# A change to a kernel

A Trainium2 kernel in Tile for eight cores. Each change is traced through the code before it is run; then its result is given, and at the end why.

## The kernel

This version passes the check below.

~~~python
import numpy as np
import ml_dtypes
import concourse.bass as bass
from concourse import mybir
from concourse.libnrt import get_dma_mask_from_physical, logical_to_physical_core_id, PhysicalAddress
BF = mybir.dt.bfloat16
F32 = mybir.dt.float32
I32 = mybir.dt.int32
ALU = mybir.AluOpType
ACTF = mybir.ActivationFunctionType
AX = mybir.AxisListType
ET = mybir.EngineType
P = 128
S = 1024
D = 512
NT = 8
H = 8
HD = 16
VW = 17
LMIN, LMAX = 1e-30, 1e28
EPS = 1e-5
def input_shard_spec():
    g = ("core_b", "hbm")
    return {
        "L0_attn_x": ("core_a", None, None),
        "L0_attn_wq": (None, g),
        "L0_attn_wk": (None, g),
        "L0_attn_wv": (None, g),
    }
def _tables():
    inv = (1.0 / 10000.0 ** (np.arange(0, HD, 2).astype(np.float32) / HD)).astype(np.float32)
    f = np.outer(np.arange(S), inv).astype(np.float32)
    c, s = np.cos(f), np.sin(f)
    cc = np.repeat(c, 2, axis=1)
    ss = np.stack([-s, s], axis=-1).reshape(S, HD)
    kap = -np.sqrt(2.0 * np.log(np.arange(S) + 1.0))[:, None]
    tab = np.concatenate([cc, ss, kap], axis=1).astype(np.float32)
    return np.ascontiguousarray(tab.reshape(NT, P, 33).transpose(1, 0, 2))
def _target(arm, r):
    node = arm.node_id_4
    phys = logical_to_physical_core_id(arm.logical - arm.logical % 8 + r, node)
    pa = PhysicalAddress.from_phys(phys, node_id=node)
    return pa, get_dma_mask_from_physical(int(arm) % 128, phys)
def _split(mask, n):
    bits = [b for b in range(16) if mask >> b & 1]
    per = len(bits) // n
    return [sum(1 << b for b in bits[i * per:(i + 1) * per]) for i in range(n)]
def kernel(tc, ins, outs):
    nc = tc.nc
    x = ins["L0_attn_x"]
    out = outs[0]
    wq, wk, wv, wo = (ins["L0_attn_" + n] for n in ("wq", "wk", "wv", "wo"))
    Wb, bb, Wr = ins["L0_ffn_W_base"], ins["L0_ffn_b_base"], ins["L0_ffn_W_router"]
    As, Bs = ins["L0_ffn_A_stack"], ins["L0_ffn_B_stack"]
    tabd = nc.inline_tensor(_tables(), name="rope_tab")
    EX = [(0, 512, 128), (512, 512, 128)]
    from contextlib import ExitStack
    with ExitStack() as es:
        cst = es.enter_context(tc.sbuf_pool(name="cst", bufs=1))
        wk_p = es.enter_context(tc.sbuf_pool(name="work", bufs=3))
        pp = es.enter_context(tc.sbuf_pool(name="pp", bufs=4))
        ps_s = es.enter_context(tc.psum_pool(name="ps_s", bufs=2))
        ps_o = es.enter_context(tc.psum_pool(name="ps_o", bufs=1))
        ps_m = es.enter_context(tc.psum_pool(name="ps_m", bufs=3))
        NE = len(EX)
        land = [[cst.tile([P, 8, 256], BF, name=f"land{e}{h}") for h in range(2)] for e in range(NE)]
        recv = [cst.tile([P, 4, EX[e][2]], BF, name=f"recv{e}") for e in range(NE)]
        flag = cst.tile([P, 2], BF, name="flag")
        flags = cst.tile([P, 8, 2], BF, name="flags")
        lall = cst.tile([P, NT, H], F32, name="lall")
        bad = cst.tile([1, 1], I32, name="bad")
        comm = {}
        def collective(extra=0):
            outs_ = [t[:] for u in land for t in u] + [t[:] for t in recv] + ([flags[:]] if extra else [])
            return tc.collective(replica_groups=[list(range(8))], sems=3 * NE + extra, shared_outs=outs_)
        first = ExitStack()
        comm["cc"] = first.enter_context(collective(1))
        nc.scalar.preload_act_table_set("natural_log_exp_and_others")
        xt = cst.tile([P, NT, D], BF, name="xt")
        xv = x[0].rearrange("(n p) d -> p n d", p=P)
        wqk = cst.tile([P, 4, 256], BF, name="wqk")
        wvt = cst.tile([P, 4, 128], BF, name="wvt")
        tab = cst.tile([P, NT, 33], F32, name="tab")
        nc.sync.dma_start(out=xt[:, 0, :], in_=xv[:, 0, :])
        nc.scalar.dma_start(out=wqk[:, :, 128:256], in_=wk.rearrange("(k p) n -> p k n", p=P))
        nc.sync.dma_start(out=xt[:, 1, :], in_=xv[:, 1, :])
        nc.scalar.dma_start(out=wqk[:, :, 0:128], in_=wq.rearrange("(k p) n -> p k n", p=P))
        nc.sync.dma_start(out=tab[:], in_=tabd[:])
        nc.scalar.dma_start(out=wvt[:], in_=wv.rearrange("(k p) n -> p k n", p=P))
        for a in (2, 4, 6):
            nc.sync.dma_start(out=xt[:, a:a + 2, :], in_=xv[:, a:a + 2, :])
        g = nc.sync.partition_id() % 4
        xown = []
        for e, (q0, nq, T) in enumerate(EX):
            t = cst.tile([T, D], BF, name=f"xown{e}")
            nc.sync.dma_start(out=t[:], in_=x[0, bass.ds(g * T + q0, T), :])
            xown.append(t)
        wo_sb = cst.tile([P, 4, D], BF, name="wo_sb")
        nc.sync.dma_start(out=wo_sb[:], in_=wo.rearrange("(k p) n -> p k n", p=P))
        wb_l = cst.tile([P, 4, D], BF, name="wb_l")
        nc.sync.dma_start(out=wb_l[:], in_=Wb.rearrange("(k p) n -> p k n", p=P))
        ar_l = cst.tile([P, D], BF, name="ar_l")
        nc.sync.dma_start(out=ar_l[:], in_=As.rearrange("e r d -> (e r) d"))
        wr_l = cst.tile([8, D], BF, name="wr_l")
        nc.sync.dma_start(out=wr_l[:], in_=Wr[:, :])
        b_l = cst.tile([P, 4, H, 16], BF, name="b_l")
        for ot in range(4):
            nc.sync.dma_start(out=b_l[:, ot], in_=Bs[:, ot * P:(ot + 1) * P, :].rearrange("e o r -> o e r"))
        bias = cst.tile([P, D], BF, name="bias")
        nc.sync.dma_start(out=bias[:], in_=bb[:].partition_broadcast(P))
        ident = cst.tile([P, P], BF, name="ident")
        nc.gpsimd.memset(ident[:], 1.0)
        nc.gpsimd.affine_select(out=ident[:], in_=ident[:], pattern=[[1, P]], compare_op=ALU.is_equal,
                                fill=0.0, base=0, channel_multiplier=-1)
        ones = cst.tile([P, P], BF, name="ones")
        nc.vector.memset(ones[:], 1.0)
        zer = cst.tile([P, D], BF, name="zer")
        nc.vector.memset(zer[:], 0.0)
        epsb = cst.tile([P, 1], F32, name="epsb")
        nc.vector.memset(epsb[:], EPS)
        tinyb = cst.tile([P, 1], F32, name="tinyb")
        nc.vector.memset(tinyb[:], 1e-30)
        qk = [cst.tile([P, 16, 32], BF, name=f"qk{i}") for i in range(3)]
        for i in range(3):
            nc.gpsimd.memset(qk[i][:].rearrange("p a b -> p (a b)").bitcast(F32), 0.0)
            nc.gpsimd.memset(qk[i][:, 8:16, 16:17], 1.0)
        vsb = cst.tile([P, NT, H, VW], BF, name="vsb")
        nc.gpsimd.memset(vsb[:, :, :, 16:17], 1.0)
        KT = [cst.tile([P, S], BF, name=f"KT{h}") for h in range(2)]
        QM = [[cst.tile([P, 4, P], BF, name=f"QM{i}{h}") for h in range(2)] for i in range(3)]
        for q in QM:
            for t in q:
                nc.gpsimd.memset(t[:].rearrange("p c d -> p (c d)").bitcast(F32), 0.0)
        at = [cst.tile([P, EX[e][1]], BF, name=f"at{e}") for e in range(NE)]
        mv = cst.tile([P, NT, 2], F32, name="mv")
        rs = cst.tile([P, NT], F32, name="rs")
        krs = cst.tile([P, H], F32, name="krs")
        def rstd(out_ap, var_ap, n):
            ln = wk_p.tile([P, 8], F32, name="ln")
            w = out_ap.shape[-1]
            nc.scalar.activation(ln[0:n, 0:w], var_ap, ACTF.Ln, bias=epsb[0:n])
            nc.scalar.activation(out_ap, ln[0:n, 0:w], ACTF.Exp, scale=-0.5)
        wsq = cst.tile([P, 4, P], BF, name="wsq")
        kr2 = cst.tile([P, H], F32, name="kr2")
        def krms0():
            nc.scalar.activation(wsq[:], wqk[:, :, 128:256], ACTF.Square)
        def krms1():
            psw = ps_m.tile([P, D], F32, name="ps")
            for k in range(4):
                nc.tensor.matmul(psw[:, 0:128], lhsT=ones[:], rhs=wsq[:, k, :], start=(k == 0), stop=(k == 3))
            nc.vector.tensor_reduce(kr2[:], psw[:, 0:128].rearrange("p (h d) -> p h d", h=H), axis=AX.X, op=ALU.add)
            ln = wk_p.tile([P, 8], F32, name="ln")
            nc.scalar.activation(ln[:], kr2[:], ACTF.Ln, scale=1.0 / 12.77 ** 2, bias=tinyb[:])
            nc.scalar.activation(krs[:], ln[:], ACTF.Exp, scale=0.5)
        tiles = [dict() for _ in range(NT)]
        def A(i):
            st = wk_p.tile([P, 6], F32, name="st")
            nc.vector.bn_stats(st[:], xt[:, i, :])
            nc.vector.bn_aggr(mv[:, i, :], st[:])
            xc = wk_p.tile([P, D], BF, name="xc", bufs=4)
            nc.vector.tensor_scalar(xc[:], xt[:, i, :], mv[:, i, 0:1], None, op0=ALU.subtract)
            tiles[i]["xc"] = xc
        def RS(a, b):
            rstd(rs[:, a:b], mv[:, a:b, 1], P)
        def T(i):
            src = tiles[i]["xc"][:]
            if i < 2:
                pt = ps_s.tile([P, 2, 8, P], BF, name="s")[:, 0, 0:4, :]
            else:
                pt = ps_m.tile([P, 4, P], BF, name="ps")[:]
            for k in range(4):
                nc.tensor.transpose(pt[:, k, :], src[:, k * P:(k + 1) * P], ident[:])
            xT = wk_p.tile([P, 4, P], BF, name="xT", bufs=4)
            if i < 4:
                nc.scalar.activation(xT[:], pt, ACTF.Copy)
            else:
                nc.vector.tensor_copy(xT[:], pt)
            tiles[i]["xT"] = xT
        def RT(i):
            tr = wk_p.tile([P, 32], F32, name="tr")
            nc.gpsimd.tensor_scalar(tr[:], tab[:, i, 0:32], rs[:, i:i + 1], 0.0, op0=ALU.mult, op1=ALU.add)
            tiles[i]["tr"] = tr
        def JP(i, half=None):
            if half in (None, 0):
                tiles[i]["pj"] = ps_m.tile([P, 384], F32, name="ps")
            pj, xT = tiles[i]["pj"], tiles[i]["xT"]
            for w, c0, c1 in ((wqk, 0, 256), (wvt, 256, 384))[slice(None) if half is None else slice(half, half + 1)]:
                for k in range(4):
                    nc.tensor.matmul(pj[:, c0:c1], lhsT=xT[:, k, :], rhs=w[:, k, :], start=(k == 0),
                                     stop=(k == 3), skip_group_check=True)
        def JR(i):
            pj = tiles[i]["pj"]
            tr = tiles[i]["tr"]
            a = wk_p.tile([P, 16, HD], F32, name="ra")
            b = wk_p.tile([P, 16, HD], F32, name="rb")
            src = pj[:, 0:256].rearrange("p (h d) -> p h d", h=16)
            nc.vector.tensor_tensor(a[:], src, tr[:, 0:16].unsqueeze(1).to_broadcast([P, 16, HD]), op=ALU.mult)
            s4 = pj[:, 0:256].rearrange("p (h d t) -> p h d t", h=16, t=2)
            b4 = b[:].rearrange("p h (d t) -> p h d t", t=2)
            sn = tr[:, 16:32].rearrange("p (d t) -> p d t", t=2)
            for t in range(2):
                nc.vector.tensor_tensor(b4[:, :, :, t], s4[:, :, :, 1 - t],
                                        sn[:, :, t].unsqueeze(1).to_broadcast([P, 16, 8]), op=ALU.mult)
            q = qk[i % 3]
            add = nc.gpsimd if i in (1, 2, 3) else nc.vector
            add.tensor_tensor(q[:, :, 0:16], a[:], b[:], op=ALU.add)
            if i >= 4:
                V(i)
        def V(i):
            pj = tiles[i]["pj"]
            vs = pj[:, 256:384].rearrange("p (h d) -> p h d", h=H)
            r = rs[:, i:i + 1]
            if i < 4:
                nc.scalar.activation(vsb[:, i, :, 0:16], vs, ACTF.Copy, scale=r)
            else:
                nc.vector.tensor_scalar(vsb[:, i, :, 0:16], vs, r, None, op0=ALU.mult)
        def L(i):
            q = qk[i % 3]
            l1 = wk_p.tile([P, H], F32, name="l1")
            nc.vector.tensor_reduce(l1[:], q[:, 0:8, 0:16], axis=AX.X, op=ALU.add, apply_absolute_value=True)
            nc.vector.scalar_tensor_tensor(q[:, 0:8, 16], l1[:], tab[:, i, 32:33], krs[:], op0=ALU.mult, op1=ALU.mult)
        def U(i):
            q = qk[i % 3][:].rearrange("p a b -> p (a b)")
            for hh in range(2):
                pq = ps_m.tile([P, 2, P], BF, name="ps")
                for z in range(2):
                    c0 = (2 * z + hh) * P
                    nc.tensor.transpose(pq[:, z, :], q[:, c0:c0 + P], ident[:])
                if hh and i < 4:
                    def cp(o_, i_):
                        nc.scalar.activation(o_, i_, ACTF.Copy)
                else:
                    cp = nc.vector.tensor_copy
                cp(KT[hh][:, i * P:(i + 1) * P], pq[:, 1, :])
                for r in range(4):
                    pr = slice(32 * r, 32 * r + 32)
                    cp(QM[i % 3][hh][pr, r, :], pq[pr, 0, :])
        def jorder(t):
            return list(range(t + 1)) if t < 4 else [t] + list(range(t))
        blocks = [(t, j) for t in range(NT) for j in jorder(t)]
        pts = {}
        otile = {}
        o2 = ps_o.tile([P, 2, H, VW], F32, name="o")
        def QK(n):
            t, j = blocks[n]
            s = ps_s.tile([P, 2, 4, P], F32, name="s")
            for hh in range(2):
                nc.tensor.matmul(s[:, hh], lhsT=KT[hh][:, j * P:(j + 1) * P],
                                 rhs=QM[t % 3][hh][:].rearrange("p a q -> p (a q)"),
                                 start=True, stop=True)
            p = pp.tile([P, 8, P], BF, name="p")
            nc.scalar.activation(p[:], s[:].rearrange("p a b q -> p (a b) q"), ACTF.Exp, scale=0.25)
            if j == t:
                for hh in range(2):
                    sl = p[:, 4 * hh:4 * hh + 4]
                    nc.gpsimd.affine_select(out=sl, in_=sl, pattern=[[0, 4], [1, P]], compare_op=ALU.is_ge,
                                            fill=0.0, base=0, channel_multiplier=-1)
            pts[n] = p
        def PV(n):
            t, j = blocks[n]
            if j == jorder(t)[0]:
                otile[t] = o2[:, t % 2]
            o, p = otile[t], pts.pop(n)
            for h in range(H):
                nc.tensor.matmul(o[:, h, :], lhsT=p[:, h, :], rhs=vsb[:, j, h, :],
                                 start=(j == jorder(t)[0] and h == 0), stop=(j == jorder(t)[-1]), skip_group_check=True)
            if j == jorder(t)[-1]:
                finish(t)
        def finish(t):
            o = otile.pop(t)
            li = lall[:, t, :]
            nc.vector.reciprocal(li, o[:, :, 16])
            on = wk_p.tile([P, H, HD], BF, name="on")
            nc.vector.tensor_tensor(on[:], o[:, :, 0:16], li.unsqueeze(2).to_broadcast([P, H, HD]), op=ALU.mult)
            tiles[t]["on"] = on
        def OT(t):
            pt = ps_m.tile([P, P], BF, name="ps")
            nc.tensor.transpose(pt[:], tiles[t]["on"][:].rearrange("p h d -> p (h d)"), ident[:])
            e = t // 4
            off = t * P - EX[e][0]
            nc.vector.tensor_copy(at[e][:, off:off + P], pt[:])
        def flag_send():
            g0 = wk_p.tile([P, NT * H], F32, name="g0")
            g1 = wk_p.tile([P, NT * H], F32, name="g1")
            la = lall[:].rearrange("p t h -> p (t h)")
            cnt = wk_p.tile([P, 1], F32, name="cnt")
            nc.vector.tensor_scalar(g0[:], la, LMIN, None, op0=ALU.is_ge)
            nc.vector.scalar_tensor_tensor(g1[:], la, LMAX, g0[:], op0=ALU.is_le, op1=ALU.mult, accum_out=cnt[:])
            nc.vector.tensor_copy(flag[:], cnt[:].to_broadcast([P, 2]))
            cc = comm["cc"]
            sem = cc.sems[3 * NE]
            inc = cc.remote_dma_broadcast_einops(flags[:], flag[:], remote_sem=sem, repeat="R p f -> S p R f")
            cc.wait_inc(sem, inc, acquire=[flags[:]])
        def flag_sum():
            cnt = wk_p.tile([P, 1], F32, name="cnt")
            nc.vector.tensor_reduce(cnt[:], flags[:, :, 0], axis=AX.X, op=ALU.add)
            cb = wk_p.tile([P, 1], BF, name="cb")
            nc.vector.tensor_copy(cb[:], cnt[:])
            pc = ps_m.tile([P, 1], F32, name="ps")
            nc.tensor.matmul(pc[0:1, :], lhsT=cb[:], rhs=ones[:, 0:1], start=True, stop=True)
            nc.vector.tensor_scalar(bad[:], pc[0:1, :], float(8 * P * NT * H), None, op0=ALU.is_lt)
        def exchange(e):
            cc = comm["cc"]
            T = EX[e][2]
            for arm in tc.SwitchCoreId([ET.Pool], n=512):
                r = arm.logical % 8
                base, me = r - r % 4, r % 4
                ts = []
                for d, m in zip(range(4), _split(0xFFFF, 4)):
                    pa, mask = _target(arm, base + d)
                    assert mask == 0xFFFF
                    ts.append(bass.RemoteDMATransfer(
                        dma_engine_mask=m, srcs=[at[e][:, d * T:(d + 1) * T]],
                        dsts=[bass.Dst(recv[e][:, me, :], rid=pa.rid, pnc=pa.pnc, write_sem=cc.sems[e].sem)],
                        alu_op=0))
                cc.remote_dma_fused(ts)
            cc.wait_inc(cc.sems[e], 16, acquire=[recv[e][:]])
        yo = [[cst.tile([EX[e][2], 256], BF, name=f"yo{e}{h}") for h in range(2)] for e in range(NE)]
        WT = cst.tile([P, 4, D], BF, name="WT")
        AT = cst.tile([P, 4, 136], BF, name="AT")
        B2 = cst.tile([P, D], BF, name="B2")
        def prep():
            for k in range(4):
                pt = ps_m.tile([P, 4, P], BF, name="ps")
                for ot in range(4):
                    nc.tensor.transpose(pt[:, ot, :], wb_l[:, ot, k * P:(k + 1) * P], ident[:])
                nc.vector.tensor_copy(WT[:, k, :], pt[:].rearrange("p a b -> p (a b)"))
                yield
            pt = ps_m.tile([P, 4, 136], BF, name="ps")
            for k in range(4):
                nc.tensor.transpose(pt[:, k, 0:128], ar_l[:, k * P:(k + 1) * P], ident[:])
                nc.tensor.transpose(pt[:, k, 128:136], wr_l[:, k * P:(k + 1) * P], ident[0:8, 0:8])
            nc.vector.tensor_copy(AT[:], pt[:])
            yield
            pt = ps_m.tile([P, 4, P], BF, name="ps")
            for ot in range(4):
                nc.tensor.transpose(pt[:, ot, :], b_l[:, ot].rearrange("p e r -> p (e r)"), ident[:])
            nc.vector.tensor_scalar(B2[:], pt[:].rearrange("p a b -> p (a b)"), 2.0, None, op0=ALU.mult)
            yield
        def epilogue(e):
            T = EX[e][2]
            R = recv[e]
            y = ps_m.tile([P, D], F32, name="ps")
            nc.tensor.matmul(y[0:T, :], lhsT=ident[0:T, 0:T], rhs=xown[e][:], start=True, stop=False)
            for s in range(4):
                nc.tensor.matmul(y[0:T, :], lhsT=R[:, s, :], rhs=wo_sb[:, s, :], start=False, stop=(s == 3))
                if s == 1:
                    yield
            st = wk_p.tile([P, 6], F32, name="st")
            mv2 = wk_p.tile([P, 2], F32, name="mv2")
            rs2 = wk_p.tile([P, 1], F32, name="rs2")
            nc.vector.bn_stats(st[0:T], y[0:T, :])
            nc.vector.bn_aggr(mv2[0:T], st[0:T])
            x1c = wk_p.tile([P, D], BF, name="x1c", bufs=2)
            nc.vector.tensor_scalar(x1c[0:T], y[0:T, :], mv2[0:T, 0:1], None, op0=ALU.subtract)
            yield
            yield
            pt = ps_m.tile([P, 4, T], BF, name="ps")
            for k in range(4):
                nc.tensor.transpose(pt[:, k, :], x1c[0:T, k * P:(k + 1) * P], ident[0:T, 0:T])
            x1T = wk_p.tile([P, 4, T], BF, name="x1T", bufs=2)
            nc.vector.tensor_copy(x1T[:], pt[:])
            rstd(rs2[0:T], mv2[0:T, 1:2], T)
            x1b = wk_p.tile([P, D], F32, name="x1b", bufs=2)
            nc.vector.tensor_tensor(x1b[0:T], y[0:T, :], bias[0:T], op=ALU.add)
            yield
            gg = ps_m.tile([P, 136], F32, name="ps")
            for k in range(4):
                nc.tensor.matmul(gg[0:T], lhsT=x1T[:, k, :], rhs=AT[:, k, :], start=(k == 0), stop=(k == 3))
            m8 = wk_p.tile([P, 8], F32, name="m8")
            lg = gg[0:T, 128:136]
            nc.vector.max(out=m8[0:T], in_=lg)
            nb = wk_p.tile([P, 1], F32, name="nb")
            nc.vector.tensor_scalar(nb[0:T], m8[0:T, 0:1], rs2[0:T], -1.0, op0=ALU.mult, op1=ALU.mult)
            ex = wk_p.tile([P, 8], F32, name="ex")
            nc.scalar.activation(ex[0:T], lg, ACTF.Exp, bias=nb[0:T], scale=rs2[0:T])
            em = wk_p.tile([P, 8], F32, name="em")
            sm = wk_p.tile([P, 1], F32, name="sm")
            nc.vector.scalar_tensor_tensor(em[0:T], lg, m8[0:T, 1:2], ex[0:T], op0=ALU.is_ge, op1=ALU.mult,
                                           accum_out=sm[0:T])
            nc.vector.reciprocal(sm[0:T], sm[0:T])
            hm = wk_p.tile([P, 8, 16], BF, name="hm")
            nc.vector.scalar_tensor_tensor(hm[0:T], gg[0:T, 0:128].rearrange("p (e r) -> p e r", e=8), sm[0:T],
                                           em[0:T].unsqueeze(2).to_broadcast([T, 8, 16]),
                                           op0=ALU.mult, op1=ALU.mult)
            f = ps_m.tile([P, D], F32, name="ps")
            for k in range(4):
                nc.tensor.matmul(f[0:T], lhsT=x1T[:, k, :], rhs=WT[:, k, :], start=(k == 0), stop=False,
                                 skip_group_check=True)
                if k == 1:
                    yield
            yield
            ph = ps_m.tile([P, P], BF, name="ps")
            nc.tensor.transpose(ph[:, 0:T], hm[0:T].rearrange("p e r -> p (e r)"), ident[0:T, 0:T])
            hT = wk_p.tile([P, P], BF, name="hT")
            nc.vector.tensor_copy(hT[:, 0:T], ph[:, 0:T])
            yield
            nc.tensor.matmul(f[0:T], lhsT=hT[:, 0:T], rhs=B2[:], start=False, stop=True, skip_group_check=True)
            for hf in range(2):
                cs = slice(256 * hf, 256 * hf + 256)
                nc.vector.scalar_tensor_tensor(yo[e][hf][:], f[0:T, cs], rs2[0:T], x1b[0:T, cs],
                                               op0=ALU.mult, op1=ALU.add)
                gather(e, hf)
        def gather(e, hf):
            q0, nq, T = EX[e]
            cc = comm["cc"]
            sem = cc.sems[NE + 2 * e + hf]
            L = land[e][hf]
            cs = slice(256 * hf, 256 * hf + 256)
            for arm in tc.SwitchCoreId([ET.Pool, ET.SP], n=512):
                r = arm.logical % 8
                pa, mask = _target(arm, 0)
                cc.remote_dma(L[:, r, :], yo[e][hf][:], remote_sem=sem, pid=pa.pnc, routing_id=pa.rid,
                              dma_engine_mask=mask)
                if r == 0:
                    cc.wait_inc(sem, 4 * 16 + 4 * 8, acquire=[L[:]])
                    for b in range(2):
                        ov = out[b, q0:q0 + nq, cs].rearrange("(g p) d -> p g d", p=P)
                        nc.sync.dma_start(out=ov, in_=L[:, 4 * b:4 * b + 4, :])
        def chain(*gs):
            for gen in gs:
                yield from gen
        from collections import deque
        N = len(blocks)
        pend = deque()
        def pv_ready(n):
            while pend:
                m = pend[0]
                t, j = blocks[m]
                lag = 3 if j == t else 2
                if n is not None and n - m < lag:
                    break
                pend.popleft()
                PV(m)
                if j == jorder(t)[-1]:
                    fin.append((n if n is not None else N, t))
        fin = []
        def fill(k):
            w = ps_m.tile([P, D], F32, name="ps")
            for _ in range(k):
                nc.tensor.matmul(w[:], lhsT=zer[:, 0:P], rhs=zer[:], start=True, stop=True)
        def stats(i, rsb=None):
            A(i)
            if rsb:
                RS(*rsb)
                for k in range(*rsb):
                    RT(k)
        def slot(f, *a):
            return lambda: f(*a)
        def X(a, b):
            for i in range(a, b):
                A(i)
            RS(a, b)
            for i in range(a, b):
                RT(i)
        def LU(i):
            L(i)
            U(i)
        plan = {
            6: [slot(RS, 4, 6), slot(RT, 4), slot(RT, 5), slot(JP, 4), slot(JR, 4), slot(A, 6), slot(A, 7)],
            7: [slot(L, 4)],
            8: [slot(U, 4), slot(T, 5)],
            9: [slot(JP, 5), slot(JR, 5)],
            10: [slot(L, 5), slot(RS, 6, 8), slot(RT, 6), slot(RT, 7)],
            11: [slot(U, 5)],
            12: [slot(T, 6)],
            13: [slot(JP, 6), slot(JR, 6)],
            14: [slot(L, 6)],
            15: [slot(U, 6)],
            17: [slot(T, 7)],
            18: [slot(JP, 7), slot(JR, 7)],
            19: [slot(L, 7)],
            20: [slot(U, 7)],
        }
        PREP = {16, 21, 22, 23, 24, 25}
        ALL = {ET.PE, ET.Activation, ET.DVE, ET.Pool}
        bg = prep()
        eps = deque()
        def step(n):
            QK(n)
            pend.append(n)
            pv_ready(n)
            while fin and fin[0][0] < n:
                _, ft = fin.pop(0)
                OT(ft)
                if ft == 3:
                    exchange(0)
                    eps.append((27, epilogue(0)))
            for f in plan.get(n, ()):
                f()
            if n in PREP:
                next(bg, None)
            if eps and eps[0][0] <= n:
                if next(eps[0][1], "end") == "end":
                    eps.popleft()
        with tc.manual_schedule(engines=ALL):
            fill(7)
            X(0, 1)
            krms0()
            T(0)
            A(1)
            RS(1, 2)
            RT(1)
            T(1)
            krms1()
            JP(0)
            JP(1)
            JR(0)
            V(0)
            L(0)
            JR(1)
            fill(2)
            U(0)
            A(2)
            V(1)
            fill(1)
            step(0)
            L(1)
            T(2)
            RS(2, 3)
            RT(2)
            U(1)
            A(3)
            JP(2)
            JR(2)
            V(2)
            T(3)
            RS(3, 4)
            RT(3)
            step(1)
            step(2)
            JP(3)
            L(2)
            U(2)
            JR(3)
            V(3)
            A(4)
            step(3)
            L(3)
            step(4)
            U(3)
            A(5)
            step(5)
            T(4)
        with tc.manual_schedule(engines={ET.Activation}):
            for n in range(6, N):
                step(n)
        with tc.manual_schedule(engines=ALL):
            pv_ready(None)
            for _, ft in fin:
                OT(ft)
            exchange(1)
            flag_send()
            for gen in [g for _, g in eps]:
                for _ in gen:
                    pass
            fill(5)
            for i, _ in enumerate(epilogue(1)):
                if i == 1:
                    fill(7)
                elif i in (3, 6, 7):
                    fill(2)
                if i == 6:
                    flag_sum()
        first.close()
        def redo(t):
            A(t)
            RS(t, t + 1)
            RT(t)
            T(t)
            JP(t)
            JR(t)
            if t < 4:
                V(t)
            nc.vector.memset(qk[t % 3][:, 0:8, 16:17], 0.0)
            U(t)
            n = (t + 1) * P
            o = otile[t] = o2[:, t % 2]
            for hh in range(2):
                for r in range(4):
                    s = ps_s.tile([P, S], F32, name="s")
                    for c in range(0, n, 512):
                        w = min(512, n - c)
                        nc.tensor.matmul(s[:, c:c + w], lhsT=QM[t % 3][hh][:, r, :], rhs=KT[hh][:, c:c + w],
                                         start=True, stop=True)
                    sc = wk_p.tile([P, S], F32, name="sc")
                    nc.vector.tensor_copy(sc[:, 0:n], s[:, 0:n])
                    nc.gpsimd.affine_select(out=sc[:, n - P:n], in_=sc[:, n - P:n], pattern=[[-1, P]],
                                            compare_op=ALU.is_ge, fill=-3.0e38, base=0, channel_multiplier=1)
                    mx = wk_p.tile([P, 1], F32, name="mx")
                    nc.vector.tensor_reduce(mx[:], sc[:, 0:n], axis=AX.X, op=ALU.max)
                    nc.vector.tensor_scalar(mx[:], mx[:], -0.25, None, op0=ALU.mult)
                    p = pp.tile([P, S], BF, name="p")
                    nc.scalar.activation(p[:, 0:n], sc[:, 0:n], ACTF.Exp, bias=mx[:], scale=0.25)
                    pt = ps_m.tile([P, NT, P], BF, name="ps")
                    for j in range(t + 1):
                        nc.tensor.transpose(pt[:, j, :], p[:, j * P:(j + 1) * P], ident[:])
                    pT = wk_p.tile([P, NT, P], BF, name="pT")
                    nc.vector.tensor_copy(pT[:, 0:t + 1], pt[:, 0:t + 1])
                    h = 4 * hh + r
                    for j in range(t + 1):
                        nc.tensor.matmul(o[:, h, :], lhsT=pT[:, j, :], rhs=vsb[:, j, h, :],
                                         start=(h == 0 and j == 0), stop=(j == t), skip_group_check=True)
            finish(t)
            OT(t)
        rv = nc.values_load(bad[0:1, 0:1], min_val=0, max_val=1)
        with tc.If(rv > 0):
            for t in range(NT):
                redo(t)
            with collective() as comm["cc"]:
                for e in range(NE):
                    exchange(e)
                    for _ in epilogue(e):
                        pass
~~~

## The check

Each version is built for the chip and then run in the instruction-level simulator with its race detector on. The run must end, and the outputs must be finite and agree with the reference within bounds. A version can fail by a data race, a semaphore race, a deadlock, NaN or inf, wrong values, a read of memory that it has not written, or a refusal by the build. The simulator fills memory that was never written with NaN and refuses most reads of bytes that still belong to an earlier tile. Tile gives a tile its slot at its first write; tiles of one tag take their slots in the order in which the code first writes them, while other ready work may be reordered; a deadlock over slots is found when the kernel is built. The race detector takes semaphore waits and drains, with what follows from them, as order. Queue order serves between TensorE's matmuls and transposes, except in the row-tile case below; on another engine it does not order a compute instruction's write after an earlier compute instruction's read, whatever the distance. It also counts as data races, when nothing orders them, two engines on one PSUM bank and 32-partition quadrant, reads included; two matmuls from different row tiles of one tiling mode into one bank and quadrant; and two Pool instructions in which different Q7 cores both read or both write the same 16 partitions, the cores being counted from each operand's start partition. A wait on an engine's compute instruction covers its earlier compute instructions. Most reads of SBUF or PSUM bytes last written under another tensor's name are refused, padding included.

## Change 1, to the kernel above

~~~diff
--- before.py
+++ after.py
@@ -83,10 +83,11 @@
         tab = cst.tile([P, NT, 33], F32, name="tab")
         nc.sync.dma_start(out=xt[:, 0, :], in_=xv[:, 0, :])
         nc.scalar.dma_start(out=wqk[:, :, 128:256], in_=wk.rearrange("(k p) n -> p k n", p=P))
+        nc.scalar.dma_start(out=wqk[:, :, 0:128], in_=wq.rearrange("(k p) n -> p k n", p=P))
+        nc.sync.dma_start(out=tab[:, 0:2], in_=tabd[:, 0:2])
         nc.sync.dma_start(out=xt[:, 1, :], in_=xv[:, 1, :])
-        nc.scalar.dma_start(out=wqk[:, :, 0:128], in_=wq.rearrange("(k p) n -> p k n", p=P))
-        nc.sync.dma_start(out=tab[:], in_=tabd[:])
         nc.scalar.dma_start(out=wvt[:], in_=wv.rearrange("(k p) n -> p k n", p=P))
+        nc.sync.dma_start(out=tab[:, 2:NT], in_=tabd[:, 2:NT])
         for a in (2, 4, 6):
             nc.sync.dma_start(out=xt[:, a:a + 2, :], in_=xv[:, a:a + 2, :])
         g = nc.sync.partition_id() % 4
@@ -140,18 +141,27 @@
             w = out_ap.shape[-1]
             nc.scalar.activation(ln[0:n, 0:w], var_ap, ACTF.Ln, bias=epsb[0:n])
             nc.scalar.activation(out_ap, ln[0:n, 0:w], ACTF.Exp, scale=-0.5)
-        wsq = cst.tile([P, 4, P], BF, name="wsq")
-        kr2 = cst.tile([P, H], F32, name="kr2")
-        def krms0():
-            nc.scalar.activation(wsq[:], wqk[:, :, 128:256], ACTF.Square)
-        def krms1():
+        wsq = cst.tile([P, 2, 256], BF, name="wsq")
+        qk2 = cst.tile([P, 16], F32, name="nrm2")
+        aug = cst.tile([P, NT, H], BF, name="aug")
+        def scale0(c):
+            cs = slice(128 * c, 128 * c + 128)
+            nc.gpsimd.tensor_tensor(wsq[:, :, cs], wqk[:, 0:2, cs], wqk[:, 0:2, cs], op=ALU.mult)
+        def scale1():
             psw = ps_m.tile([P, D], F32, name="ps")
-            for k in range(4):
-                nc.tensor.matmul(psw[:, 0:128], lhsT=ones[:], rhs=wsq[:, k, :], start=(k == 0), stop=(k == 3))
-            nc.vector.tensor_reduce(kr2[:], psw[:, 0:128].rearrange("p (h d) -> p h d", h=H), axis=AX.X, op=ALU.add)
+            for k in range(2):
+                nc.tensor.matmul(psw[:, 0:256], lhsT=ones[:], rhs=wsq[:, k, :], start=(k == 0), stop=(k == 1))
+            nc.vector.tensor_reduce(qk2[:], psw[:, 0:256].rearrange("p (h d) -> p h d", d=HD), axis=AX.X, op=ALU.add)
+            pr = wk_p.tile([P, H], F32, name="pr")
+            nc.vector.tensor_tensor(pr[:], qk2[:, 0:8], qk2[:, 8:16], op=ALU.mult)
             ln = wk_p.tile([P, 8], F32, name="ln")
-            nc.scalar.activation(ln[:], kr2[:], ACTF.Ln, scale=1.0 / 12.77 ** 2, bias=tinyb[:])
+            nc.scalar.activation(ln[:], pr[:], ACTF.Ln, scale=0.25, bias=tinyb[:])
             nc.scalar.activation(krs[:], ln[:], ACTF.Exp, scale=0.5)
+        def scale2():
+            nc.vector.tensor_tensor(aug[:], tab[:, :, 32:33].to_broadcast([P, NT, H]),
+                                    krs[:].unsqueeze(1).to_broadcast([P, NT, H]), op=ALU.mult)
+        def L(i):
+            nc.gpsimd.tensor_copy(qk[i % 3][:, 0:8, 16], aug[:, i, :])
         tiles = [dict() for _ in range(NT)]
         def A(i):
             st = wk_p.tile([P, 6], F32, name="st")
@@ -183,10 +193,13 @@
         def JP(i, half=None):
             if half in (None, 0):
                 tiles[i]["pj"] = ps_m.tile([P, 384], F32, name="ps")
-            pj, xT = tiles[i]["pj"], tiles[i]["xT"]
+                tiles[i]["pv"] = tiles[i]["pj"]
+            else:
+                tiles[i]["pv"] = ps_m.tile([P, 384], F32, name="ps")
+            xT = tiles[i]["xT"]
             for w, c0, c1 in ((wqk, 0, 256), (wvt, 256, 384))[slice(None) if half is None else slice(half, half + 1)]:
                 for k in range(4):
-                    nc.tensor.matmul(pj[:, c0:c1], lhsT=xT[:, k, :], rhs=w[:, k, :], start=(k == 0),
+                    nc.tensor.matmul(tiles[i]["pv" if c0 else "pj"][:, c0:c1], lhsT=xT[:, k, :], rhs=w[:, k, :], start=(k == 0),
                                      stop=(k == 3), skip_group_check=True)
         def JR(i):
             pj = tiles[i]["pj"]
@@ -202,23 +215,18 @@
                 nc.vector.tensor_tensor(b4[:, :, :, t], s4[:, :, :, 1 - t],
                                         sn[:, :, t].unsqueeze(1).to_broadcast([P, 16, 8]), op=ALU.mult)
             q = qk[i % 3]
-            add = nc.gpsimd if i in (1, 2, 3) else nc.vector
+            add = nc.gpsimd if i > 0 else nc.vector
             add.tensor_tensor(q[:, :, 0:16], a[:], b[:], op=ALU.add)
             if i >= 4:
                 V(i)
         def V(i):
-            pj = tiles[i]["pj"]
-            vs = pj[:, 256:384].rearrange("p (h d) -> p h d", h=H)
+            vs = tiles[i]["pv"]
+            vs = vs[:, 256:384].rearrange("p (h d) -> p h d", h=H)
             r = rs[:, i:i + 1]
             if i < 4:
                 nc.scalar.activation(vsb[:, i, :, 0:16], vs, ACTF.Copy, scale=r)
             else:
                 nc.vector.tensor_scalar(vsb[:, i, :, 0:16], vs, r, None, op0=ALU.mult)
-        def L(i):
-            q = qk[i % 3]
-            l1 = wk_p.tile([P, H], F32, name="l1")
-            nc.vector.tensor_reduce(l1[:], q[:, 0:8, 0:16], axis=AX.X, op=ALU.add, apply_absolute_value=True)
-            nc.vector.scalar_tensor_tensor(q[:, 0:8, 16], l1[:], tab[:, i, 32:33], krs[:], op0=ALU.mult, op1=ALU.mult)
         def U(i):
             q = qk[i % 3][:].rearrange("p a b -> p (a b)")
             for hh in range(2):
@@ -496,47 +504,50 @@
         with tc.manual_schedule(engines=ALL):
             fill(7)
             X(0, 1)
-            krms0()
             T(0)
+            scale0(1)
+            scale0(0)
             A(1)
+            JP(0, 0)
             RS(1, 2)
+            T(1)
+            scale1()
             RT(1)
-            T(1)
-            krms1()
-            JP(0)
-            JP(1)
             JR(0)
-            V(0)
+            scale2()
             L(0)
-            JR(1)
+            L(1)
+            L(2)
+            JP(1, 0)
             fill(2)
             U(0)
+            JR(1)
             A(2)
-            V(1)
-            fill(1)
+            JP(0, 1)
+            V(0)
             step(0)
-            L(1)
-            T(2)
             RS(2, 3)
             RT(2)
+            T(2)
+            JP(1, 1)
+            V(1)
             U(1)
-            A(3)
             JP(2)
             JR(2)
+            A(3)
+            step(1)
+            step(2)
             V(2)
-            T(3)
             RS(3, 4)
             RT(3)
-            step(1)
-            step(2)
+            T(3)
+            U(2)
             JP(3)
-            L(2)
-            U(2)
             JR(3)
-            V(3)
             A(4)
             step(3)
             L(3)
+            V(3)
             step(4)
             U(3)
             A(5)
@@ -572,7 +583,7 @@
             JR(t)
             if t < 4:
                 V(t)
-            nc.vector.memset(qk[t % 3][:, 0:8, 16:17], 0.0)
+            nc.gpsimd.memset(qk[t % 3][:, 0:8, 16:17], 0.0)
             U(t)
             n = (t + 1) * P
             o = otile[t] = o2[:, t % 2]
~~~

### Trace

1. Hunks in the diff's order.
 - Loads: the `wq` load moves ahead on the scalar queue. `tab` is loaded in two parts, `[:, 0:2]` and `[:, 2:NT]`.
 - `krms0/krms1/kr2` go. `wsq` becomes `[P, 2, 256]`; `qk2 [P,16]`, `aug [P,8,8]` BF and work tile `pr` are new; `scale0/1/2` and a new `L` appear (Pool, PE, DVE, ACT; ps tag "ps").
 - `JP` gets a second PSUM tile, `pv`, for half 1.
 - `JR` adds on Pool for every i > 0. `V` reads `pv`. The old `L` and its tag l1 go.
 - The opening schedule is reordered, with split `JP(0,·)` and `JP(1,·)`.
 - `redo`'s memset of column 16 moves to Pool.

2. Loads. Is every byte of `tab` written before use? `tabd[:, 0:2]` and `tabd[:, 2:NT]` together cover rows 0..7 of shape [128,8,33]. `RT(0)` and `RT(1)` need only the first part. `scale2` reads `tab[:, :, 32:33]` for all eight rows, so it depends on both DMAs under the same tensor name. Tile tracks both writers. Nothing is left unwritten.

3. `scale0(1)`, then `scale0(0)`, write columns 128:256 and 0:128 of `wsq[:, 0:2]`. Both inputs are `wqk[:, 0:2, cs]` in SBUF, so Pool touches no PSUM. All operands start at partition 0, so each Q7 core keeps to its own 16 partitions. `scale1` reads `wsq[:, k, :]` for k = 0, 1, that is 2 × 256 columns, all written. The output `psw[:, 0:256]` takes 1024 bytes of one bank. The view `(h d)` with d = 16 gives 16 sums, matching `qk2 [P,16]`. `pr` multiplies q heads 0:8 by k heads 8:16, both SBUF.

4. Is the new scale right? Two of four row groups are summed, so each sum estimates half of the full squared norm. The full product is 4·q2·k2. The score deviation is |q||k|/4, whose square is 4·q2·k2/16 = 0.25·q2·k2. That is `scale=0.25` inside Ln, then `Exp, scale=0.5`. The old 12.77 is 4 × 3.19, with 3.19 the ratio of l1 to l2 for 16 normal values, so both forms aim at the same size. The shift multiplies key column 16, which is 1.0, so it is constant over the keys of a row and cancels in the softmax, bf16 rounding included. The remaining risk is range: the shift no longer follows each row's own |q|. `flag_send` tests 1/l against `LMIN, LMAX` and `redo` handles failures. The weights' size is not printed.

5. `aug`: `tab[:, :, 32:33].to_broadcast([P, NT, H])` times `krs[:].unsqueeze(1)` fills [P,8,8]. `L(i)` copies `aug[:, i, :]`, eight elements, to `qk[i % 3][:, 0:8, 16]`, also eight. Both are SBUF and BF, legal on Pool. `L` is called for 0, 1, 2, 3 and, in the plan, for 4 to 7.

6. Does an early `L` clobber a column still needed? `L(0..2)` go to three different `qk` tiles. `L(3)` writes `qk[0]` after `U(0)`; `L(4)` at step 7 writes `qk[1]` after `U(1)`; `L(5)` at 10 writes `qk[2]` after `U(2)`. The last, `L(7)` at 19, writes `qk[1]` after `U(4)` at 8. `JR` writes columns 0:16 only, so both parts survive until `U(i)`. PE's reads in `U` come before the writes and Tile adds the cross-engine waits. Pool never reads `qk`, so no Pool write follows a Pool read there. The earlier whole-tile memsets are Pool writes on the same cores' partitions.

7. `JP` and `V`. With half 0, `pv` = `pj`; with half 1, `pv` is a new tile. With None, both weight groups go to `pj`, as before. `"pv" if c0 else "pj"` sends c0 = 256 to `pv`. `V` reads 256:384, the written columns; `JR` reads 0:256. Each split tile has its own bank, and its first matmul has start. In `redo`, `JP(t)` resets both keys.

8. Slots of tag "ps" (three), in code order: fill w, pj0, psw, pj1, w2, pq, pq, pv0, pt2, pv1, pq, pq, pj2. w needs no reader, so pj1 takes its slot. w2 takes that of pj0 (freed by `JR(0)`) or psw (freed by the reduce); both precede on DVE. `U(0)`'s two pq take the other slot and w2's. While pj1 is held, two slots turn over. pv0 needs a pq copied or `JR(1)` done; neither needs PE work behind `JP(0, 1)`. pt2 and pv1 are freed by ACT's `T(2)` copy and `V(1)`. pj2 is held to `V(2)`; steps 1 and 2 ask for no "ps" slot. pj3 is held across step 3, which does PV(0) and PV(1) but no `OT`; `V(3)` then frees it before step 4's `OT(0)`. Every wait is on earlier work.

9. Cross-engine cycle in the forced order? Pool: RT(0), scale0 twice, RT(1), L(0..2), JR(1)'s add, step 0's select. L(0) needs DVE's `scale2`, which needs ACT's `krs`, which needs DVE's `pr` and PE's psw. On DVE, `scale1`'s reduce, `JR(0)` and `scale2` come in that order; on ACT, `T(1)`'s copy precedes the Ln. PE has T(1), then scale1's matmuls, which wait on Pool's scale0, ahead of everything in doubt. No loop closes.

10. Reads against writes in attention. Block 1 is (1,0), and `U(1)` precedes `step(1)`; block 3 is t = 2, and `U(2)` precedes `step(3)`; block 6 is t = 3, and `U(3)` follows step 4. PV(0) runs at step 3 after `V(0)`, PV(2) at step 5 after `V(1)`, PV(5) at step 8 after `V(2)`, PV(9) at step 12 after `V(3)`.

11. Work tiles. xT has four buffers: xT0 is used up to `JP(0, 1)`, and its slot is next wanted by T(4). tr has three: `RT(3)` takes tr0 after `JR(0)`. `pr` replaces `l1` in size and `aug` adds 128 bytes, so space hardly moves.

12. `redo`: the Pool memset follows `JR(t)`'s add on other columns and precedes `U(t)`'s PE read. Tile orders that. `krms0`, `krms1` and `kr2` have no remaining users.

13. Forecast: no certain fault is found. The riskiest new access is the early `L(0..2)` together with the split `pv` tiles; `nc.gpsimd.tensor_copy(qk[i % 3][:, 0:8, 16], aug[:, i, :])` writes only column 16 of separate tiles, and slot order holds. What stays open is range for unusually large weights, guarded by `redo`. A pass is expected.

Verdict before the run: it passes the check (chance of passing: 83 in 100).

### Result

The version passed the check.

## Why change 1 passed

A near version deadlocked:

~~~text
concourse.bass_interp.DeadlockException: Deadlock detected!
Tile qk2_203 (needed by I-265, InstTensorReduce from kernel.py::154) is waiting for a slot of tag 'qk2' (without tag= or offset=, a tile's tag is its name) of pool 'cst' (bufs=1); all of that tag's slots are held by qk2_174.
Tile ps_288 (needed by I-289, InstMatmult from kernel.py::449) is waiting for a slot of tag 'ps' (without tag= or offset=, a tile's tag is its name) of pool 'ps_m' (bufs=3); all of that tag's slots are held by ps_247, ps_262, ps_283.
If the tiles on a line above must be live at the same time, raise bufs= for their tag or give some of them another tag.
[cut]
~~~

From that version to this one:

~~~diff
--- before.py
+++ after.py
@@ -143,5 +143,5 @@
             nc.scalar.activation(out_ap, ln[0:n, 0:w], ACTF.Exp, scale=-0.5)
         wsq = cst.tile([P, 2, 256], BF, name="wsq")
-        qk2 = cst.tile([P, 16], F32, name="qk2")
+        qk2 = cst.tile([P, 16], F32, name="nrm2")
         aug = cst.tile([P, NT, H], BF, name="aug")
         def scale0(c):
~~~

The easiest place to break was the name of the new statistics tile. `qk = [cst.tile([P, 16, 32], BF, name=f"qk{i}") for i in range(3)]` already makes a tile named qk2 in `cst`, a pool with `bufs=1`. By the message, a tile without `tag=` or `offset=` takes its name as its tag, so a second tile named qk2 would share one slot with `qk[2]`. The line that keeps it right is `qk2 = cst.tile([P, 16], F32, name="nrm2")`: a tag of its own, whatever the Python variable is called.

The near version differs only in `name="qk2"` there. Its message says qk2_203, needed by the InstTensorReduce I-265, waits for a slot held by qk2_174. The reduce is likely `nc.vector.tensor_reduce(qk2[:], ...)` in `scale1`, and the holder likely the bf16 `qk[2]`, first written by its memset. That holder cannot be released: `L(2)` still has to write it from `aug`, which needs `krs`, which needs this very reduce, and `U(2)` and later users follow. The matmul I-289 waiting for a "ps" slot is likely the knock-on: psw stays unread, and `JR(0)`, which would free pj0, comes after the reduce in the forced order on DVE. Tile found the cycle at build time.

On a chip. No chip run of this version is shown, and a pass in the simulator leaves that open.

The trace in hindsight. The forecast was right. One detail of step 1 is false, without effect on the result: the `wq` load does not move ahead on the scalar queue, whose order is wk, wq, wv before and after; it only moves in the code ahead of the sync queue's load of `xt[:, 1, :]`. The trace did not test the decisive point, though: step 1 lists `qk2 [P,16]` as new and no step compares `name="nrm2"` with the names that `f"qk{i}"` makes. Steps 8 and 9, on slots and the forced order, carried the pass; their lists recount correctly, with three "ps" slots and PV(0) and PV(1) at step 3, but they take the slot of `qk2` for granted. The doubt in step 13 about range is settled for the drawn inputs only; other weights are not run. Whether this run entered `redo` is not printed.

To carry over. When a change adds a tile to a pool with `bufs=1`, compare its `name=` with every name in that pool, those built by f-strings in a loop included, because a tile without `tag=` or `offset=` shares its slot by name.
